# A change to a kernel

A Trainium2 kernel in raw Bass. Each change is traced through the code before it is run; then its result is given, and at the end why.

## The inputs

From the reference program:

~~~python
kernel_name = 'mk_conv_preact_d4_conv_nchw16_02b452'
~~~

The reference program's inputs, by name, type and shape:

~~~text
x: float32 [4, 16, 512, 512]
L0_conv_blk1_w1: float32 [1, 3, 5, 5]
L0_conv_blk1_b1: float32 [1]
L0_conv_blk1_w2: float32 [1, 3, 5, 5]
L0_conv_blk1_b2: float32 [1]
L0_conv_blk1_w3: float32 [1, 3, 5, 5]
L0_conv_blk1_b3: float32 [1]
L0_conv_blk1_a: float32 []
L0_conv_blk1_b: float32 []
L0_conv_blk1_c: float32 []
L0_conv_blk2_w1: float32 [1, 3, 5, 5]
L0_conv_blk2_b1: float32 [1]
L0_conv_blk2_w2: float32 [1, 3, 5, 5]
L0_conv_blk2_b2: float32 [1]
L0_conv_blk2_w3: float32 [1, 3, 5, 5]
L0_conv_blk2_b3: float32 [1]
L0_conv_blk2_a: float32 []
L0_conv_blk2_b: float32 []
L0_conv_blk2_c: float32 []
L1_conv_weight_int8: float32 [16, 16, 3, 3]
L1_conv_scale_weight: float32 [16]
L1_conv_bias: float32 [16]
L3_conv_w_real: float32 [16, 16, 3, 3]
L3_conv_w_imag: float32 [16, 16, 3, 3]
L3_conv_b_real: float32 [16]
L3_conv_b_imag: float32 [16]
~~~

## The kernel

This version passes the check below. Parts that the changes do not touch are left out, as marked.

~~~python
from contextlib import ExitStack
import numpy as np
import concourse.bass as bass
from concourse import mybir
F32 = mybir.dt.float32
F16 = mybir.dt.float16
ALU = mybir.AluOpType
ACT = mybir.ActivationFunctionType
AX = mybir.AxisListType
NB, NC, NH, NW = 4, 16, 512, 512
PAD = 8
PW = NW + 2 * PAD
RW = 2 * PW
DX = [-8, -4, -2, -1, 0, 1, 2, 4, 8]
GS = 32.0
YS = 1024.0
WS = 1024.0
NPIX = 2 * NH * NW
MAGIC = 12582912.0
def split16(a):
    hi = a.astype(np.float16)
    return hi, (a - hi.astype(np.float64)).astype(np.float16)
def constants():
# ... lines 24 to 27 left out
    for var, (start, out0) in enumerate([(0, 0), (56, 64), (NH - 32, NH - 16)]):
# ... lines 29 to 42 left out
    th = 2 * np.pi / NW
    for p in range(128):
        r, ch = p // 16, p % 16
# ... lines 46 to 66 left out
    for pi in range(2):
        for k in range(2):
            win = 2 * (128 * k + np.arange(128)) + pi
# ... lines 70 to 76 left out
    phi = np.zeros((48, 64, 128))
    for o in range(16):
        for r in range(8):
            hh = 8 * np.arange(64) + r
# ... lines 81 to 87 stand in the diff
    h = 128 * np.arange(4)[None, :] + np.arange(128)[:, None]
    hcs = np.zeros((128, 4, 32), np.float32)
    hcs[:, :, 0:3] = np.stack([np.ones((128, 4)), np.cos(th * h), np.sin(th * h)], 2)
# ... lines 91 to 98 left out
class Count:
    def __init__(self, sem):
        self.sem, self.n = sem, 0
    def add(self, inc):
        self.n += inc
        return (self, self.n)
class Queue:
    def __init__(self):
        self.ops, self.seen = [], {}
    def wait(self, *tokens):
        for t in tokens:
            if t is None:
                continue
            count, value = t
            if self.seen.get(id(count), 0) < value:
                self.seen[id(count)] = value
                self.ops.append(lambda e, s=count.sem, v=value: e.wait_ge(s, v))
    def do(self, fn, count=None, inc=1, waits=()):
        self.wait(*waits)
        if count is None:
            self.ops.append(fn)
            return None
        self.ops.append(lambda e: fn(e).then_inc(count.sem, inc))
        return count.add(inc)
# ... lines 123 to 125 left out
def build(nc, a, k, out):
    x = a["x"]
    xs = nc.dram_tensor("xs", (NB, NC // 2, NH, 2, RW), F16).ap()
    ys = nc.dram_tensor("ys", (NB, NC // 2, NH, 2, RW), F16).ap()
    x1 = nc.dram_tensor("x1", (NB, NH, NC, NW), F32).ap()
    x2 = nc.dram_tensor("x2", (NB, NH, NC, NW), F32).ap()
    x3 = nc.dram_tensor("x3", (NB, NH, NC, NW), F32).ap()
    mom = nc.dram_tensor("mom", (NB, 4, 3, NC, NW), F32).ap()
    def dram(t, off, ap):
        return bass.AP(tensor=t.tensor, offset=t.offset + off, ap=ap)
    top = ExitStack()
    with top:
        counts = []
        def count(name):
            counts.append(Count(top.enter_context(nc.semaphore(name))))
            return counts[-1]
        sp, act, dve, pool, pe = (Queue() for _ in range(5))
        queues = {"sp": sp, "act": act, "dve": dve, "pool": pool, "pe": pe}
        ch = {n: count("step_" + n) for n in queues}
        last = [None]
        def step(name, fn):
            last[0] = queues[name].do(fn, ch[name], 16 if name == "sp" else 1, [last[0]])
            return last[0]
        def barrier():
            tokens = [(c, c.n) for c in counts if c.n]
            for q in queues.values():
                q.wait(*tokens)
            last[0] = None
# ... lines 154 to 156 left out
        def sb(ctx, name, shape, dt):
            return ctx.enter_context(nc.sbuf_tensor(name, shape, dt))
        def ps(ctx, name, shape, dt=F32):
            return ctx.enter_context(nc.psum_tensor(name, shape, dt))
        ones = sb(top, "ones", [128, 128], F32)
        pt = sb(top, "pt", [128, 64], F32)
        wc = sb(top, "wc", [128, 2, 2, 3, 9, 32], F16)
        cscale = sb(top, "cscale", [128, 2], F32)
        cbias = sb(top, "cbias", [128, 2], F32)
# ... lines 166 to 199 left out
        def weights0(ctx):
# ... lines 201 to 206 left out
            c2 = sb(ctx, "c2", [128, 16], F32)
            s0 = sb(ctx, "s0", [128, 2, 2], F32)
            tf = sb(ctx, "tf", [128, 3, 9, 32], F32)
# ... lines 210 to 216 stand in the diff
                for d, nm in enumerate("abc"):
                    sp.do(lambda e, d=d, blk=blk, pre=pre: e.dma_start(wd[:, blk, d, :], a[f"{pre}w{d + 1}"].rearrange("a k y x -> (a k y) x")), wl, 16)
                    sp.do(lambda e, d=d, blk=blk, nm=nm, pre=pre: e.dma_start(pv[:, blk, d:d + 1], dram(a[pre + nm], 0, [[0, 128], [1, 1]])), wl, 16)
                    sp.do(lambda e, d=d, blk=blk, pre=pre: e.dma_start(pv[:, blk, 3 + d:4 + d], dram(a[f"{pre}b{d + 1}"], 0, [[0, 128], [1, 1]])), wl, 16)
            sp.do(lambda e: e.dma_start(emb[:, :, :], k["emb"]), wl, 16)
# ... lines 222 to 227 stand in the diff
                        step("dve", lambda e, blk=blk, d=d, to=to, fr=fr, n=n: e.tensor_scalar(
                            we[:, blk, d, to:to + n], wd[:, blk, d, fr:fr + n], pv[0:15, blk, d:d + 1], None, ALU.mult))
            for d in range(3):
                step("pe", lambda e, d=d: e.matmul(p1[0:27, 0:18], emb[:, d, :], we[:, :, d, :], start=d == 0, stop=d == 2))
# ... lines 232 to 242 stand in the diff
            step("pe", lambda e: e.matmul(p1[:, 32:34], ones[0:27, :], c2[0:27, 13:15], start=True, stop=True))
            for blk in range(2):
                inverse(p1[:, 32 + blk:33 + blk], c2, s0[:, blk, :])
                sc = GS if blk == 0 else YS
# ... lines 247 to 249 left out
                dve.wait(t3)
# ... lines 251 to 257 left out
        def weights13(ctx, psum):
# ... lines 259 to 297 left out
            def part0():
                pe.wait(loaded)
                step("pe", lambda e: e.matmul(p1[:, 0:432], rep[:, :], w16[:, :, :].rearrange("p j n -> p (j n)"), start=True, stop=True))
            def part1():
                dve.wait(loaded)
# ... lines 303 to 328 left out
            def part3():
# ... lines 330 to 348 left out
                tt(vm[:, 1], vf[:, :, :], vm[:, 0], ALU.subtract)
                ts(blhs[:, :], blhs[:, :], sv[0:2, 0:1], ALU.mult, GS, ALU.mult)
                ts(sv[:, 1:2], sv[:, 1:2], 1.0 / GS)
            def apart(fn):
                def run():
                    other, last[0] = last[0], chain[0]
                    fn()
                    chain[0], last[0] = last[0], other
                return run
            yield [apart(fn) for fn in (part0, part1, part2, part3)]
        def norm_input(ctx):
            xin = [sb(ctx, f"a_x{i}", [128, 2, 2048], F32) for i in range(2)]
            h = sb(ctx, "a_hl", [128, 8, 2, PW], F16)
            st = sb(ctx, "a_st", [128, 8, 6], F32)
            m = sb(ctx, "a_mv", [128, 1, 2], F32)
            mm = sb(ctx, "a_mr", [128, 2], F32)
            p1 = ps(ctx, "a_p", [128, 512])
            ld = [count(f"a_ld{i}") for i in range(2)]
            sd = count("a_sd")
            a_hi, a_lo, a_bn, a_g, a_pad = (count("a_" + n) for n in ("hi", "lo", "bn", "g", "pad"))
            lo_t, hi_t, g_t, xs_t, tok = {}, {}, {}, {}, {}
            d = f_t[0][:, 0:1]
            def load(i):
                b, g = divmod(i, 8)
                src = x[b, 2 * g:2 * g + 2].rearrange("c (p r) w -> p c (r w)", r=4)
                tok[i] = sp.do(lambda e: e.dma_start(xin[i % 2][:, :, :], src), ld[i % 2], 16, [lo_t.get(i - 2)])
# ... lines 375 to 377 left out
            def v0(i):
                for j in range(8):
                    t = dve.do(lambda e, j=j: e.bn_stats(st[:, j, :], xin[i % 2][:, j // 4, 512 * (j % 4):512 * (j % 4) + 512]), a_bn, 1, [tok[i]])
                last[0] = t
                step("dve", lambda e: e.bn_aggr(m[:, 0, :], st[:, :, :].rearrange("p a b -> p (a b)")))
            def p0(i):
                step("pe", lambda e: e.matmul(p1[:, 0:1], ones[:, :], m[:, :, 0], start=True, stop=True))
            def v1(i):
                step("dve", lambda e: e.tensor_scalar(mm[:, 0:1], p1[:, 0:1], 1.0 / 128, None, ALU.mult))
                step("dve", lambda e: e.tensor_tensor(d, m[:, :, 0], mm[:, 0:1], ALU.subtract))
                step("dve", lambda e: e.scalar_tensor_tensor(d, d, d, m[:, :, 1], ALU.mult, ALU.add))
            def p1_(i):
                step("pe", lambda e: e.matmul(p1[:, 1:2], ones[:, :], d, start=True, stop=True))
            def v2(i):
                step("dve", lambda e: e.tensor_scalar(f_t[1][:, 0:1], p1[:, 1:2], 1.0 / 128, None, ALU.mult))
                root(f_t[1][:, 0:1], rstd[:, 0:1], 1, eps5)
                t = step("dve", lambda e: e.tensor_scalar(mm[:, 1:2], rstd[:, 0:1], GS, None, ALU.mult))
                xv = xin[i % 2][:, :, :].rearrange("p c n -> p (c n)")
                g_t[i] = dve.do(lambda e: e.tensor_scalar(xv, xv, mm[:, 0:1], mm[:, 1:2], ALU.subtract, ALU.mult), a_g, 1, [t])
                last[0] = g_t[i]
            def s2(i):
                xr, (hi, lo) = views(i)
                hi_t[i] = act.do(lambda e: e.activation(hi, xr, ACT.Copy), a_hi, 1, [g_t[i], (sd, sd.n) if sd.n else None])
            def v3(i):
                xr, (hi, lo) = views(i)
                lo_t[i] = dve.do(lambda e: e.tensor_tensor(lo, xr, hi, ALU.subtract), a_lo, 1, [hi_t[i]])
            def s3(i):
                hv = h[:, :, :, :].rearrange("p r l w -> p (r l) w")
                pool.do(lambda e: e.tensor_copy(hv[:, :, 0:PAD], hv[:, :, 2 * PAD:PAD:-1]), a_pad, 1, [lo_t[i]])
                t = pool.do(lambda e: e.tensor_copy(hv[:, :, PAD + NW:PW], hv[:, :, PW - PAD - 2:PW - 2 * PAD - 2:-1]), a_pad, 1)
# ... lines 408 to 577 stand in the diff
            for b in range(NB):
                step("dve", lambda e, b=b: e.tensor_tensor(tmp[:, 8 * b:8 * b + 8], tab[:, 8 * b:8 * b + 8], pt[:, 8:16], ALU.mult))
            return step("dve", lambda e: e.tensor_reduce(dst, tmp[:, 0:32].rearrange("p (b g) -> p b g", g=8), AX.X, ALU.add))
        @phase
        def _(ctx):
# ... lines 583 to 588 left out
            qr = sb(ctx, "d_qr", [128, 4], F32)
            qb = sb(ctx, "d_qb", [128, 4], F32)
            p1 = ps(ctx, "d_p", [128, 512])
            pp = ps(ctx, "d_pp", [128, 4, 512])
            G = 5
            NG = 17
            NXD = 4
            xin = [sb(ctx, f"d_x{i}", [128, G, NW], F32) for i in range(NXD)]
            qt = [sb(ctx, f"d_q{i}", [128, G, NW + 2], F16) for i in range(2)]
            tq = [sb(ctx, f"d_t{i}", [128, NW], F32) for i in range(3)]
            te = [sb(ctx, f"d_e{i}", [128, NW], F32) for i in range(3)]
            st = [sb(ctx, f"d_st{i}", [128, 85, 6], F32) for i in range(2)]
            mv = sb(ctx, "d_mv", [128, 4, 3, 2], F32)
            ld = [count(f"d_ld{i}") for i in range(NXD)]
# ... lines 603 to 632 left out
            NI = NB * NG
            x_t, pe_t, ev_t, q_t, o_t = {}, {}, {}, {}, {}
            agg_t = {}
            def load(i):
                b, g = divmod(i, NG)
                src = dram(x1[b], 6 * G * g * NC * NW, [[NW, 128], [6 * NC * NW, G], [1, NW]])
                return sp.do(lambda e: e.dma_start(xin[i % NXD][:, :, :], src), ld[i % NXD], 16,
                             [(sd[i % NXD], sd[i % NXD].n) if i >= NXD else None, x_t.get(G * (i - NXD + 1) - 1)])
# ... lines 641 to 655 stand in the diff
                pe.wait(q_t[n], ev_t.get(n - 4))
                for dx in range(3):
                    for wl in range(2):
                        pe_t[i] = pe.do(lambda e, dx=dx, wl=wl: e.matmul(
# ... lines 660 to 662 left out
            def add(n):
                i, w_ = divmod(n, G)
                b, g = divmod(i, NG)
                xi, e3, pg = xin[i % NXD], te[n % 3], pp[:, n % 4, :]
                xw = xi[:, w_, :]
# ... lines 668 to 670 left out
                if w_ == G - 1:
                    base = x2[b]
# ... lines 673 to 679 left out
            def measure(n):
                i, w_ = divmod(n, G)
                b, g = divmod(i, NG)
                s, xw = st[b % 2], xin[i % NXD][:, w_, :]
                x_t[n] = dve.do(lambda e: e.bn_stats(s[:, G * g + w_, :], xw), d_bn, 1, [o_t[n], agg_t.get(b - 2)])
                if (g, w_) == (NG - 1, G - 1):
# ... lines 686 to 705 stand in the diff
            w8 = pt[:, 16:24]
            rhs = f_t[0]
            step("dve", lambda e: e.tensor_scalar(own_v[:, :, :], mv[:, :, 0, :], pt[:, 24:25], None, ALU.mult))
# ... lines 709 to 724 left out
            barrier()
        @phase
        def _(ctx):
# ... lines 728 to 737 stand in the diff
            mv3 = sb(ctx, "e_mv", [128, 64, 2], F32)
            pv = ps(ctx, "e_pv", [128, 4, 512])
            po = ps(ctx, "e_po", [128, 3, 512])
            pm = ps(ctx, "e_pm", [128, 512])
            ld = [count(f"e_ld{i}") for i in range(NXE)]
            sd = [count(f"e_sd{i}") for i in range(NXE)]
            ms = [count(f"e_ms{i}") for i in range(2)]
            e_g, e_hi, e_lo, e_pv, e_vh, e_vl, e_po, e_x, e_bn, e_pm, e_mo = (
                count("e_" + n) for n in ("g", "hi", "lo", "pv", "vh", "vl", "po", "xx", "bn", "pm", "mo"))
            step("sp", lambda e: e.dma_start(band[:, :], k["band"]))
            step("sp", lambda e: e.dma_start(hcs[:, :, :], k["hcs"]))
            step("dve", lambda e: e.scalar_tensor_tensor(nb[:, :], mean[:, 0:32], -1.0, rstd[:, 0:32], ALU.mult, ALU.mult))
            for q_ in (pe, act):
# ... lines 751 to 757 stand in the diff
                return sp.do(lambda e: e.dma_start(xin[i % NXE][:, :, :], src), ld[i % NXE], 16,
                             [(sd[i % NXE], sd[i % NXE].n) if i >= NXE else None, bn_t.get(i - NXE)])
            def cols(j):
                return max(0, 128 * j - 8), min(512, 128 * j + 136)
            tok = {z: load(z) for z in range(4)}
# ... lines 763 to 770 left out
            def first(i):
                h, v = hl[i % 3], vl[i % 2]
                for wb in range(4):
                    n = 4 * i + wb
                    pg = pv[:, n % 4, :]
                    pe.wait(lo_t[i], pv_t.get(n - 4))
                    for hb in range(4):
                        c0, c1 = cols(hb)
                        for l in range(2):
                            t = pe.do(lambda e, pg=pg, hb=hb, l=l, wb=wb, c0=c0, c1=c1: e.matmul(
                                pg[:, c0:c1], h[:, l, hb, 128 * wb:128 * wb + 128], band[:, c0 - 128 * hb + 8:c1 - 128 * hb + 8],
                                start=(hb == 0 and l == 0), stop=(hb == 3 and l == 1), skip_group_check=True),
                                e_pv if (hb, l) == (3, 1) else None)
                    if wb == 3:
# ... lines 785 to 790 stand in the diff
            def second(i):
                b, c = divmod(i, NC)
                xi, v, s = xin[i % NXE], vl[i % 2], st[i % 2]
# ... lines 794 to 800 stand in the diff
                            t = pe.do(lambda e, pg=pg, hb=hb, l=l, wb=wb, c0=c0, c1=c1: e.matmul(
                                pg[:, c0:c1], v[:, l, wb, 128 * hb:128 * hb + 128], band[:, c0 - 128 * wb + 8:c1 - 128 * wb + 8],
                                start=(wb == 0 and l == 0), stop=(wb == 3 and l == 1), skip_group_check=True),
                                e_po if (wb, l) == (3, 1) else None)
# ... lines 805 to 811 left out
            def third(i):
                b, c = divmod(i, NC)
                xi = xin[i % NXE]
                pe.wait(x_t[4 * i + 3], mo_t.get(i - 1))
# ... lines 816 to 821 left out
                dst = dram(x3, (b * NH * NC + c) * NW, [[NC * NW, 128], [128 * NC * NW, 4], [1, NW]])
# ... lines 823 to 838 left out
            barrier()
# ... lines 840 to 851 left out
            barrier()
        @phase
        def _(ctx):
            fm = sb(ctx, "f_m", [128, 2, 4], F32)
            fr = sb(ctx, "f_r", [128, 2, 4], F32)
            one = sb(ctx, "f_one", [128, 1], F32)
            NXF = 10
            xin = [sb(ctx, f"f_x{i}", [128, NW], F32) for i in range(NXF)]
# ... lines 860 to 864 left out
            mt = [sb(ctx, f"f_mt{i}", [128, 2, 6, 128], F16) for i in range(2)]
            mw = [sb(ctx, f"f_mw{i}", [128, 2, 96], F32) for i in range(2)]
            mwh = [sb(ctx, f"f_mwh{i}", [128, 2, 96], F16) for i in range(2)]
            kk = [sb(ctx, f"f_kk{i}", [128, 18], F32) for i in range(2)]
# ... lines 869 to 875 stand in the diff
            kp = ps(ctx, "f_kp", [128, 512])
# ... lines 877 to 882 stand in the diff
            dve.wait(fc_t)
            step("dve", lambda e: e.memset(one[:, :], 1.0))
            step("dve", lambda e: e.tensor_scalar(ci[:, :, :, :], cs[:, :, :, :], sv[:, 1:2], None, ALU.mult))
# ... lines 886 to 890 left out
            for q_ in (dve, pe, act, pool):
                q_.wait(ready)
            items = [("sum", b, 0) for b in range(NB)] + [("row", b, ht) for ht in range(64) for b in range(NB)]
            NI = len(items)
            hl_free, gT_free, qh_free, tp_free, qp_free, kp_free, g_t, hi_t = ({} for _ in range(8))
            k_t, y_t, t_t, p_t, add_t, o_t = ({} for _ in range(6))
            lo_t, gT_t, ql_t, mt_t, mt_free, e_t, mw_free = ({} for _ in range(7))
            def load(i):
                kind, b, ht = items[i]
                if kind == "sum":
                    src = dram(mom[b], 0, [[NW, 48], [48 * NW, 4], [1, NW]])
                    return sp.do(lambda e: e.dma_start(sx[:, b, :, :], src), sl[b], 16)
                src = dram(x3[b], 128 * ht * NW, [[NW, 128], [1, NW]])
                return sp.do(lambda e: e.dma_start(xin[i % NXF][:, :], src), ld[i % NXF], 16,
                             [(sd[i % NXF], sd[i % NXF].n) if sd[i % NXF].n else None])
            tok = {}
# ... lines 907 to 944 left out
            def turn(i):
# ... lines 946 to 948 left out
                pe.wait(lo_t[i], tp_free.get(i - 2))
# ... lines 950 to 956 left out
            def hilbert(i):
                n = rows_of(i)
                T, qq = gT[i % 2], qh[i % 3]
                pe.wait(gT_t[i], qp_free.get(i - 1))
# ... lines 961 to 971 left out
            def mix(i):
# ... lines 973 to 979 left out
                pe.wait(ql_t[i], lo_t[i], mt_t[ht] if kind == "row" else None, kp_free.get(i - 1))
# ... lines 981 to 1003 left out
                    return t
                extra = []
# ... lines 1006 to 1012 stand in the diff
                pe.wait(t_t.get(i - 1))
                tc = product(1, 2, 3)
# ... lines 1015 to 1019 left out
                for z in range(2):
                    y_t[i] = act.do(lambda e, z=z: e.activation(a0[0:n, z], P[0:n, 0, 256 * z:256 * z + 256], ACT.Identity,
                                                                bias=k_[0:n, 16 + z:17 + z], scale=inv), f_y0_, 1, [t0, k_t[i], o_t.get(i - 2)])
                p_t[i] = (tc, ts_)
            def waves(i):
                kind, b, ht = items[i]
# ... lines 1026 to 1036 left out
            def finish(i):
                kind, b, ht = items[i]
                n = rows_of(i)
                a0, a1, xi = y0[i % 2], t1[i % 2], xin[i % NXF]
# ... lines 1041 to 1049 stand in the diff
                          sd[i % NXF], 16, [t])
                o_t[i] = t
            for z in range(NB + 5):
                tok[z] = load(z)
# ... lines 1054 to 1075 left out
            barrier()
        blk = top.enter_context(nc.Block())
# ... lines 1078 to 1108 left out
~~~

## The check

Each version is built for the chip and then run in the instruction-level simulator with its race detector on. The run must end, and the outputs must be finite and agree with the reference within bounds. A version can fail by a data race, a semaphore race, a deadlock, NaN or inf, wrong values, a read of memory that it has not written, or a refusal by the build. The simulator fills memory that was never written with NaN and refuses most reads of bytes that still belong to an earlier tile.

## Change 1, to the kernel above

~~~diff
--- before.py
+++ after.py
@@ -81,7 +81,8 @@
             phi[o, :, r * 16 + o] = -16
             phi[16 + o, :, r * 16 + o] = -16 * np.cos(th * hh)
             phi[32 + o, :, r * 16 + o] = -16 * np.sin(th * hh)
-    c["phi"] = np.stack(split16(phi), 1)
+    hi, lo = split16(phi)
+    c["phi"] = np.concatenate([hi, hi, lo[16:48]])
     c["id16"] = np.eye(128, dtype=np.float16)
     c["id32"] = np.eye(128, dtype=np.float32)
     c["band"] = (np.abs(np.arange(144)[None, :] - 8 - np.arange(128)[:, None]) <= 8).astype(np.float16)
@@ -210,7 +211,6 @@
             p1 = ps(ctx, "p1", [128, 512])
             p3 = ps(ctx, "p3", [128, 3, 2, 512])
             wl = count("w0_ld")
-            step("dve", lambda e: e.memset(ones[:, :], 1.0))
             step("dve", lambda e: e.memset(we[:, :, :, :], 0.0))
             for blk in range(2):
                 pre = f"L0_conv_blk{blk + 1}_"
@@ -222,6 +222,7 @@
             loaded = sp.do(lambda e: e.dma_start(sel[:, :, :, :], k["sel"]), wl, 16)
             yield
             dve.wait(loaded)
+            pe.wait(loaded)
             for blk in range(2):
                 for d, runs in enumerate([[(2, 0, 5)], [(1, 0, 2), (4, 2, 1), (6, 3, 2)], [(0, 0, 2), (4, 2, 1), (7, 3, 2)]]):
                     for to, fr, n in runs:
@@ -232,11 +233,13 @@
             step("dve", lambda e: e.tensor_copy(cc[:, :, :].rearrange("p b d -> p (b d)"), p1[0:27, 0:18]))
             ready = last[0]
             for var in range(3):
+                yield
                 for col in range(32):
                     t3 = pe.do(lambda e, var=var, col=col: e.matmul(
                         p3[:, var, col // 16, 18 * (col % 16):18 * (col % 16) + 18], sel[:, var, col, :],
                         cc[:, :, :].rearrange("p b d -> p (b d)"), start=True, stop=True),
                         ch["pe"] if (var, col) == (2, 31) else None, 1, [ready])
+            yield t3
             for blk in range(2):
                 step("dve", lambda e, blk=blk: e.tensor_tensor(c2[0:27, 4:13], cc[:, blk, :], cc[:, blk, :], ALU.mult))
                 step("dve", lambda e, blk=blk: e.tensor_reduce(c2[0:27, 13 + blk:14 + blk], c2[0:27, 4:13], AX.X, ALU.add))
@@ -408,170 +411,199 @@
                 b, g = divmod(i, 8)
                 dst = xs[b, g].rearrange("(p r) c w -> p (r c w)", r=4)
                 xs_t[i] = sp.do(lambda e: e.dma_start(dst, h[:, :, :, :].rearrange("p r l w -> p (r l w)")), sd, 16, [t])
-            return xs_t, ((v0, p0), (v1, p1_), (v2, s2), (v3, s3)), load, p1
+            return xs_t, ((v0, p0), (v1, p1_), (v2, s2), (v3, s3)), load, p1, xin, lo_t
         x1min = sb(top, "x1min", [128, 64], F32)
         x1max = sb(top, "x1max", [128, 64], F32)
         mv1 = sb(top, "mv1", [128, 32, 2], F32)
-        def block(blk, src, xs_t=None, stages=None, load_x=None, parts=None):
-            with ExitStack() as ctx:
-                n_ = f"c{blk}_"
-                win = [sb(ctx, f"{n_}w{i}", [128, 16, RW], F16) for i in range(3)]
-                tt_ = [sb(ctx, f"{n_}t{i}", [128, 512], F32) for i in range(3)]
-                ld = [count(f"{n_}ld{i}") for i in range(3)]
-                sd = [count(f"{n_}sd{i}") for i in range(2)]
-                c_pe, c_act, c_hi, c_lo, c_pad = (count(n_ + n) for n in ("pe", "act", "hi", "lo", "pad"))
-                pp = ps(ctx, n_ + "p", [128, 4, 512])
-                if blk == 0:
-                    yt = [sb(ctx, f"{n_}y{i}", [128, 4, 2, PW], F16) for i in range(2)]
-                    for z in (0, 1, 2, 3):
-                        stages[z][0](1), stages[z][1](1)
-                    load_x(3)
-                    for z in (0, 1):
-                        stages[z][0](2), stages[z][1](2)
-                else:
-                    xt = [sb(ctx, f"{n_}x{i}", [128, 4, 512], F32) for i in range(2)]
-                    xd = [count(f"{n_}xd{i}") for i in range(2)]
-                    st = sb(ctx, n_ + "st", [128, 8, 6], F32)
-                NU = NB * 16
-                pe_t, ev_t, out_t = {}, {}, {}
-                agg = [None]
-                def load(u):
-                    b, pq = divmod(u, 16)
-                    p, half = divmod(pq, 2)
-                    buf, c = win[u % 3], ld[u % 3]
-                    waits = [pe_t.get(u - 3)]
-                    if blk == 0:
-                        waits += [xs_t[8 * b + g] for g in range(max(0, p - 1), min(8, p + 2))]
-                    for j in range(4):
-                        chn = 2 * p - 1 + j
-                        chn = 1 if chn < 0 else (NC - 2 if chn >= NC else chn)
-                        base = src[b, chn // 2, :, chn % 2, :]
-                        one = (0, 0) if half == 0 else (NH - 32, 15)
-                        r0, k0 = (8, 1) if half == 0 else (16 * 16 - 8, 0)
-                        dst = buf[32 * j:32 * j + 32, :, :]
-                        sp.do(lambda e, dst=dst, base=base, r0=r0, k0=k0: e.dma_start(
-                            dst[:, k0:k0 + 15, :], dram(base, 2 * r0 * RW, [[2 * RW, 32], [32 * RW, 15], [1, RW]])), c, 16, waits)
-                        t = sp.do(lambda e, dst=dst, base=base, one=one: e.dma_start(
-                            dst[:, one[1], :], dram(base, 2 * one[0] * RW, [[2 * RW, 32], [1, RW]])), c, 16)
-                    return t
-                def rows(t, u, j, m, row, chan):
-                    b, pq = divmod(u, 16)
-                    p, half = divmod(pq, 2)
-                    return dram(t, b * NC * NH * NW + (2 * p + m) * chan + (256 * half + 16 * j) * row,
-                                [[row, 16], [64 * row, 4], [1, NW]])
-                tok = {0: load(0), 1: load(1)}
-                for u in range(NU):
-                    if blk == 1 and u + 2 < NU:
-                        tok[u + 2] = load(u + 2)
-                    half = u % 2
-                    nxt = (u + 1) // 2 + 2
-                    buf = win[u % 3]
-                    if blk == 1:
-                        xw = xt[u % 2]
-                        for j, m in ((j, m) for j in range(4) for m in range(2)):
-                            xtok = sp.do(lambda e, xw=xw, u=u, j=j, m=m: e.dma_start(
-                                xw[32 * j + m:32 * j + 32:2, :, :], rows(x, u, j, m, NW, NH * NW)), xd[u % 2], 16,
-                                [(sd[u % 2], sd[u % 2].n) if u >= 2 else None])
-                    for g in range(4):
-                        n = 4 * u + g
-                        pg = pp[:, n % 4, :]
-                        between = ()
-                        if blk == 0 and nxt < 8 * NB and g // 2 == half:
-                            between = stages[(g + 2) % 4]
-                            between[0](nxt)
-                        if blk == 0 and u in (1, 3) and g < 2:
-                            between = (None, parts[u - 1 + g])
-                            if g == 1:
-                                between[1]()
-                        pe.wait(tok[u], ev_t.get(n - 4))
-                        for di, dx in enumerate(DX):
-                            for ps_i, (wl, xl) in enumerate(((0, 0), (0, 1), (1, 0))):
-                                for j in range(4):
-                                    bk = 4 * g + j
-                                    var = 0 if (half, bk) == (0, 0) else (2 if (half, bk) == (1, 15) else 1)
-                                    op = (lambda e, pg=pg, j=j, wl=wl, xl=xl, var=var, di=di, dx=dx, ps_i=ps_i, bk=bk, buf=buf: e.matmul(
-                                        pg[32 * j:32 * j + 32, :], wc[:, blk, wl, var, di, :],
-                                        buf[:, bk, xl * PW + PAD + dx:xl * PW + PAD + dx + NW],
-                                        start=(di == 0 and ps_i == 0), stop=(di == 8 and ps_i == 2), tile_position=(0, 32 * j)))
-                                    fin = di == 8 and ps_i == 2 and j == 3
-                                    t = pe.do(op, c_pe if fin else None)
-                        if g == 3:
-                            pe_t[u] = t
-                        if between and between[0]:
-                            between[1](nxt)
-                        elif between and g == 0:
-                            between[1]()
-                        tl = tt_[n % 3]
-                        ev_t[n] = act.do(lambda e, tl=tl, pg=pg: e.activation(
-                            tl[:, :], pg, ACT.Tanh, bias=cbias[:, blk:blk + 1], scale=cscale[:, blk:blk + 1]), c_act, 1,
-                            [t, out_t.get(n - 3)])
-                        if blk == 0:
-                            y = yt[u % 2]
-                            hi, lo = y[:, g, 0, PAD:PAD + NW], y[:, g, 1, PAD:PAD + NW]
-                            th = dve.do(lambda e, hi=hi, tl=tl: e.tensor_scalar(hi, tl[:, :], YS, None, ALU.mult), c_hi, 1,
-                                        [ev_t[n], (sd[u % 2], sd[u % 2].n) if u >= 2 and g == 0 else None])
-                            out_t[n] = dve.do(lambda e, hi=hi, lo=lo, tl=tl: e.scalar_tensor_tensor(
-                                lo, tl[:, :], YS, hi, ALU.mult, ALU.subtract), c_lo, 1, [th])
-                        else:
-                            xg = xw[:, g, :]
-                            out_t[n] = dve.do(lambda e, xg=xg, tl=tl: e.tensor_tensor(xg, tl[:, :], xg, ALU.add), c_lo, 1, [ev_t[n], xtok])
-                            bt = dve.do(lambda e, xg=xg, g=g, half=half: e.bn_stats(st[:, 4 * half + g, :], xg), c_hi, 1, [out_t[n], agg[0]])
-                    if blk == 0:
-                        yv = y[:, :, :, :].rearrange("p r l w -> p (r l) w")
-                        pool.do(lambda e, hv=yv: e.tensor_copy(hv[:, :, 0:PAD], hv[:, :, 2 * PAD:PAD:-1]), c_pad, 1, [out_t[4 * u + 3]])
-                        pt_ = pool.do(lambda e, hv=yv: e.tensor_copy(hv[:, :, PAD + NW:PW], hv[:, :, PW - PAD - 2:PW - 2 * PAD - 2:-1]), c_pad, 1)
-                        b, pq = divmod(u, 16)
-                        yd = ys[b, pq // 2].rearrange("(q g j v) m w -> q j (v m) g w", q=2, g=4, j=4)[half]
-                        for j in range(4):
-                            sp.do(lambda e, y=y, yd=yd, j=j: e.dma_start(
-                                yd[j], y[32 * j:32 * j + 32].rearrange("p r l w -> p r (l w)")),
-                                sd[u % 2], 16, [pt_])
-                        if u + 2 < NU:
-                            tok[u + 2] = load(u + 2)
-                        if half == 0 and nxt + 2 < 8 * NB:
-                            load_x(nxt + 2)
-                    else:
-                        xa = xw[:, :, :].rearrange("p g w -> p (g w)")
-                        dve.do(lambda e, xa=xa, u=u: e.tensor_reduce(x1max[:, u:u + 1], xa, AX.X, ALU.max), c_hi, 1, [bt])
-                        dve.do(lambda e, xa=xa, u=u: e.tensor_reduce(x1min[:, u:u + 1], xa, AX.X, ALU.min), c_hi, 1, [bt])
-                        if half == 1:
-                            agg[0] = dve.do(lambda e, u=u: e.bn_aggr(mv1[:, u // 2, :], st[:, :, :].rearrange("p a b -> p (a b)")), c_hi, 1, [bt])
-                        for j, m in ((j, m) for j in range(4) for m in range(2)):
-                            sp.do(lambda e, xw=xw, u=u, j=j, m=m: e.dma_start(
-                                rows(x1, u, j, m, NC * NW, NW), xw[32 * j + m:32 * j + 32:2, :, :]), sd[u % 2], 16, [out_t[4 * u + 3]])
-                barrier()
         with ExitStack() as ctx:
-            xs_t, stages, load_x, psum = norm_input(ctx)
+            xs_t, stages, load_x, psum, xa, lo_t = norm_input(ctx)
             w13 = weights13(ctx, psum)
             next(w13)
+            NU = NB * 16
+            tt_ = [sb(ctx, f"c_t{i}", [128, 512], F32) for i in range(3)]
+            yt = [sb(ctx, f"c_y{i}", [128, 4, 2, PW], F16) for i in range(2)]
+            st = sb(ctx, "c_st", [128, 8, 6], F32)
+            ld = [count(f"c_ld{i}") for i in range(3)]
+            sd = [[count(f"c{k}_sd{i}") for i in range(2)] for k in range(2)]
+            xd = [count(f"c_xd{i}") for i in range(2)]
+            c_pe, c_act, c_hi, c_lo, c_pad = (count("c_" + n) for n in ("pe", "act", "hi", "lo", "pad"))
+            pe_t, ev_t, out_t, ys_t, tok, xtok, mm_t = {}, {}, {}, {}, {}, {}, {}
+            agg = [None]
+            dve.do(lambda e: e.memset(ones[:, :], 1.0))
             with ExitStack() as inner:
                 w0 = weights0(inner)
-                next(w0)
+                cell = [None]
+                def more():
+                    other, last[0] = last[0], cell[0]
+                    t = next(w0, None)
+                    cell[0], last[0] = last[0], other
+                    return t
                 load_x(0)
+                more()
                 load_x(1)
                 parts = next(w13)
-                next(w0)
-                for z in stages:
-                    z[0](0), z[1](0)
+                (v0, p0), (v1, p1), (v2, s2), (v3, s3) = stages
+                v0(0), p0(0), v1(0), p1(0)
+                more()
+                v2(0), s2(0)
+                more()
+                v3(0), s3(0)
                 load_x(2)
-                last[0] = None
-                drained = [(c, c.n) for c in ch.values() if c.n]
-                for q_ in (sp, act, pe, dve, pool):
-                    q_.wait(*drained)
-            block(0, xs, xs_t, stages, load_x, parts)
-        block(1, ys)
+                v0(1), p0(1), v1(1)
+                more()
+                p1(1), v2(1), s2(1)
+                sel_free = more()
+                v3(1), s3(1)
+                load_x(3)
+                v0(2), p0(2), v1(2), p1(2)
+                more()
+                drained = cell[0]
+            win = [sb(ctx, f"c_w{i}", [128, 16, RW], F16) for i in range(3)]
+            pp = ps(ctx, "c_p", [128, 4, 512])
+            def place(u):
+                blk, r = divmod(u, NU)
+                b, pq = divmod(r, 16)
+                return blk, b, pq // 2, pq % 2
+            def load(u):
+                blk, b, p, half = place(u)
+                src = ys if blk else xs
+                buf, c = win[u % 3], ld[u % 3]
+                near = range(max(0, p - 1), min(8, p + 2))
+                waits = [pe_t.get(u - 3)]
+                if blk:
+                    waits += [ys_t[16 * b + 2 * g + q] for g in near for q in range(2)]
+                else:
+                    waits += [xs_t[8 * b + g] for g in near]
+                if u < 3:
+                    waits += [sel_free if u == 0 else drained]
+                for j in range(4):
+                    chn = 2 * p - 1 + j
+                    chn = 1 if chn < 0 else (NC - 2 if chn >= NC else chn)
+                    base = src[b, chn // 2, :, chn % 2, :]
+                    one = (0, 0) if half == 0 else (NH - 32, 15)
+                    r0, k0 = (8, 1) if half == 0 else (16 * 16 - 8, 0)
+                    dst = buf[32 * j:32 * j + 32, :, :]
+                    sp.do(lambda e, dst=dst, base=base, r0=r0, k0=k0: e.dma_start(
+                        dst[:, k0:k0 + 15, :], dram(base, 2 * r0 * RW, [[2 * RW, 32], [32 * RW, 15], [1, RW]])), c, 16, waits)
+                    tok[u] = sp.do(lambda e, dst=dst, base=base, one=one: e.dma_start(
+                        dst[:, one[1], :], dram(base, 2 * one[0] * RW, [[2 * RW, 32], [1, RW]])), c, 16)
+            def rows(t, u, j, m, row, chan):
+                blk, b, p, half = place(u)
+                return dram(t, b * NC * NH * NW + (2 * p + m) * chan + (256 * half + 16 * j) * row,
+                            [[row, 16], [64 * row, 4], [1, NW]])
+            def xwin(u):
+                return xa[u % 2][:, 0, :].rearrange("p (g w) -> p g w", w=NW)
+            def load_res(u):
+                s = sd[1][u % 2]
+                waits = [mm_t.get(u - 2), (s, s.n) if s.n else lo_t[8 * NB - 2 + u % 2]]
+                for j, m in ((j, m) for j in range(4) for m in range(2)):
+                    xtok[u] = sp.do(lambda e, j=j, m=m: e.dma_start(
+                        xwin(u)[32 * j + m:32 * j + 32:2, :, :], rows(x, u, j, m, NW, NH * NW)), xd[u % 2], 16, waits)
+            def products(u, g):
+                blk, b, p, half = place(u)
+                n = 4 * u + g
+                pg, buf = pp[:, n % 4, :], win[u % 3]
+                pe.wait(tok[u], ev_t.get(n - 4))
+                for di, dx in enumerate(DX):
+                    for z, (wl, xl) in enumerate(((0, 0), (0, 1), (1, 0))):
+                        for j in range(4):
+                            bk = 4 * g + j
+                            var = 0 if (half, bk) == (0, 0) else (2 if (half, bk) == (1, 15) else 1)
+                            fin = (di, z, j) == (8, 2, 3)
+                            t = pe.do(lambda e, j=j, wl=wl, xl=xl, var=var, di=di, dx=dx, z=z, bk=bk: e.matmul(
+                                pg[32 * j:32 * j + 32, :], wc[:, blk, wl, var, di, :],
+                                buf[:, bk, xl * PW + PAD + dx:xl * PW + PAD + dx + NW],
+                                start=(di == 0 and z == 0), stop=(di == 8 and z == 2), tile_position=(0, 32 * j)),
+                                c_pe if fin else None)
+                if g == 3:
+                    pe_t[u] = t
+                tl = tt_[n % 3]
+                ev_t[n] = act.do(lambda e: e.activation(
+                    tl[:, :], pg, ACT.Tanh, bias=cbias[:, blk:blk + 1], scale=cscale[:, blk:blk + 1]), c_act, 1,
+                    [t, out_t.get(n - 3)])
+            def halves(u, g):
+                n, s = 4 * u + g, sd[0][u % 2]
+                y, tl = yt[u % 2], tt_[n % 3]
+                hi, lo = y[:, g, 0, PAD:PAD + NW], y[:, g, 1, PAD:PAD + NW]
+                th = dve.do(lambda e: e.tensor_scalar(hi, tl[:, :], YS, None, ALU.mult), c_hi, 1,
+                            [ev_t[n], (s, s.n) if u >= 2 and g == 0 else None])
+                out_t[n] = dve.do(lambda e: e.scalar_tensor_tensor(lo, tl[:, :], YS, hi, ALU.mult, ALU.subtract), c_lo, 1, [th])
+            def send_y(u):
+                blk, b, p, half = place(u)
+                y = yt[u % 2]
+                hv = y[:, :, :, :].rearrange("p r l w -> p (r l) w")
+                pool.do(lambda e: e.tensor_copy(hv[:, :, 0:PAD], hv[:, :, 2 * PAD:PAD:-1]), c_pad, 1, [out_t[4 * u + 3]])
+                t = pool.do(lambda e: e.tensor_copy(hv[:, :, PAD + NW:PW], hv[:, :, PW - PAD - 2:PW - 2 * PAD - 2:-1]), c_pad, 1)
+                yd = ys[b, p].rearrange("(q g j v) m w -> q j (v m) g w", q=2, g=4, j=4)[half]
+                for j in range(4):
+                    ys_t[u] = sp.do(lambda e, j=j: e.dma_start(yd[j], y[32 * j:32 * j + 32].rearrange("p r l w -> p r (l w)")),
+                                    sd[0][u % 2], 16, [t])
+            def total(u, g):
+                blk, b, p, half = place(u)
+                n, xw, tl = 4 * u + g, xwin(u), tt_[(4 * u + g) % 3]
+                out_t[n] = dve.do(lambda e: e.tensor_tensor(xw[:, g, :], tl[:, :], xw[:, g, :], ALU.add), c_lo, 1, [ev_t[n], xtok[u]])
+                return dve.do(lambda e: e.bn_stats(st[:, 4 * half + g, :], xw[:, g, :]), c_hi, 1, [out_t[n], agg[0]])
+            def send_x1(u, t):
+                blk, b, p, half = place(u)
+                r, xw = u - NU, xwin(u)
+                flat = xw.rearrange("p g w -> p (g w)")
+                dve.do(lambda e: e.tensor_reduce(x1max[:, r:r + 1], flat, AX.X, ALU.max), c_hi, 1, [t])
+                mm_t[u] = dve.do(lambda e: e.tensor_reduce(x1min[:, r:r + 1], flat, AX.X, ALU.min), c_hi, 1, [t])
+                if half == 1:
+                    agg[0] = dve.do(lambda e: e.bn_aggr(mv1[:, r // 2, :], st[:, :, :].rearrange("p a b -> p (a b)")), c_hi, 1, [t])
+                for j, m in ((j, m) for j in range(4) for m in range(2)):
+                    sp.do(lambda e, j=j, m=m: e.dma_start(
+                        rows(x1, u, j, m, NC * NW, NW), xw[32 * j + m:32 * j + 32:2, :, :]), sd[1][u % 2], 16,
+                        [out_t[4 * u + 3]])
+            load(0)
+            load(1)
+            pe.wait(drained)
+            act.wait(drained)
+            for u in range(2 * NU):
+                blk, b, p, half = place(u)
+                nxt = (u + 1) // 2 + 2
+                if blk and u + 2 < 2 * NU:
+                    load(u + 2)
+                for g in range(4):
+                    between = ()
+                    if nxt < 8 * NB and g // 2 == half:
+                        between = stages[(g + 2) % 4]
+                        between[0](nxt)
+                    if (u, g) == (2, 3):
+                        parts[1]()
+                    if (u, g) == (4, 3):
+                        parts[3]()
+                    products(u, g)
+                    if between:
+                        between[1](nxt)
+                    if (u, g) == (2, 2):
+                        parts[0]()
+                    if (u, g) == (3, 1):
+                        parts[2]()
+                    t = (total if blk else halves)(u, g)
+                if blk:
+                    send_x1(u, t)
+                else:
+                    send_y(u)
+                if NU <= u + 1 < 2 * NU:
+                    load_res(u + 1)
+                if not blk:
+                    load(u + 2)
+                if half == 0 and nxt + 2 < 8 * NB:
+                    load_x(nxt + 2)
+            barrier()
         chs = sb(top, "f_chs", [128, 2, 64], F32)
         cs = sb(top, "f_cs", [128, 2, 2, 256], F32)
         ci = sb(top, "f_ci", [128, 2, 2, 256], F32)
         hil = sb(top, "f_hil", [128, 2, 2, 2, 260], F16)
-        phi = sb(top, "f_phi", [48, 2, 64, 128], F16)
+        phi = sb(top, "f_phi", [128, 64, 128], F16)
         id16 = sb(top, "f_id", [128, 128], F16)
         bmov = sb(top, "f_bm", [2, 512], F32)
         fc = count("f_const")
         fc_t = sp.do(lambda e: e.dma_start(chs[:, :, :], k["chs"]), fc, 16)
         fc_t = sp.do(lambda e: e.dma_start(cs[:, :, :, :], dram(k["cs"], 0, [[0, 128], [1, 1024]])), fc, 16)
         fc_t = sp.do(lambda e: e.dma_start(hil[:, :, :, :, :], k["hil"]), fc, 16)
-        fc_t = sp.do(lambda e: e.dma_start(phi[:, :, :, :], k["phi"]), fc, 16)
+        fc_t = sp.do(lambda e: e.dma_start(phi[:, :, :], k["phi"]), fc, 16)
         fc_t = sp.do(lambda e: e.dma_start(id16[:, :], k["id16"]), fc, 16)
         fc_t = sp.do(lambda e: e.dma_start(bmov[:, :], k["bmov"].rearrange("a b c -> a (b c)")), fc, 16)
         def own(dst, tab, tmp):
@@ -641,15 +673,22 @@
             tok = {0: load(0), 1: load(1)}
             for q_ in (dve, pe, act, pool):
                 q_.wait(ready)
-            def quantise(n):
+            def scale_in(n):
                 i, w_ = divmod(n, G)
                 b = i // NG
-                t3, xw, qw = tq[n % 3], xin[i % NXD][:, w_, :], qt[i % 2][:, w_, 1:NW + 1]
-                t = act.do(lambda e: e.activation(t3[:, :], xw, ACT.Identity, bias=qb[:, b:b + 1], scale=qr[:, b:b + 1]),
-                           d_n, 1, [tok[i], q_t.get(n - 3)])
-                t = dve.do(lambda e: e.tensor_scalar(t3[:, :], t3[:, :], MAGIC, MAGIC + 127.0, ALU.add, ALU.min), d_q, 1, [t])
+                t3, xw, w = tq[n % 3], xin[i % NXD][:, w_, :], [tok[i], q_t.get(n - 3)]
+                if w_ == 2:
+                    n_t[n] = dve.do(lambda e: e.tensor_scalar(t3[:, :], xw, qr[:, b:b + 1], qb[:, b:b + 1], ALU.mult, ALU.add), d_q, 1, w)
+                else:
+                    n_t[n] = act.do(lambda e: e.activation(t3[:, :], xw, ACT.Identity, bias=qb[:, b:b + 1], scale=qr[:, b:b + 1]), d_n, 1, w)
+            def whole(n):
+                t3 = tq[n % 3]
+                r_t[n] = dve.do(lambda e: e.tensor_scalar(t3[:, :], t3[:, :], MAGIC, MAGIC + 127.0, ALU.add, ALU.min), d_q, 1, [n_t[n]])
+            def clip(n):
+                i, w_ = divmod(n, G)
+                t3, qw = tq[n % 3], qt[i % 2][:, w_, 1:NW + 1]
                 q_t[n] = dve.do(lambda e: e.tensor_scalar(qw, t3[:, :], MAGIC - 127.0, -MAGIC, ALU.max, ALU.add), d_q, 1,
-                                [t, pe_t.get(i - 2)])
+                                [r_t[n], pe_t.get(i - 2)])
             def convolve(n):
                 i, w_ = divmod(n, G)
                 qi, pg = qt[i % 2], pp[:, n % 4, :]
@@ -686,20 +725,23 @@
                     for z, (s0, s1) in enumerate(((0, 85), (0, 1), (84, 85))):
                         agg_t[b] = dve.do(lambda e, z=z, s0=s0, s1=s1: e.bn_aggr(
                             mv[:, b, z, :], s[:, s0:s1, :].rearrange("p a b -> p (a b)")), d_bn, 1, [x_t[n]])
-            c_t = {}
+            c_t, n_t, r_t = {}, {}, {}
             NT = G * NI
-            quantise(0)
-            for n in range(NT + 4):
-                if n + 1 < NT:
-                    quantise(n + 1)
-                if n < NT:
+            for n in range(-2, NT + 4):
+                if 0 <= n + 2 < NT:
+                    scale_in(n + 2)
+                if 0 <= n + 1 < NT:
+                    whole(n + 1)
+                if n >= 4:
+                    measure(n - 4)
+                if 0 <= n + 1 < NT:
+                    clip(n + 1)
+                if 0 <= n < NT:
                     convolve(n)
                 if 2 <= n < NT + 2:
                     add(n - 2)
-                if n >= 4:
-                    measure(n - 4)
                 i, w_ = divmod(n, G)
-                if w_ == 1 and i + 2 < NI:
+                if n >= 0 and w_ == 1 and i + 2 < NI:
                     tok[i + 2] = load(i + 2)
             barrier()
             own_v = sb(ctx, "d_own", [128, 4, 2], F32)
@@ -728,10 +770,11 @@
             band = sb(ctx, "e_band", [128, 144], F16)
             hcs = sb(ctx, "e_hcs", [128, 4, 32], F32)
             nb = sb(ctx, "e_nb", [128, 32], F32)
-            NXE = 6
+            NXE = 8
             xin = [sb(ctx, f"e_x{i}", [128, 4, NW], F32) for i in range(NXE)]
             gt = [sb(ctx, f"e_g{i}", [128, 4, NW], F32) for i in range(2)]
             hl = [sb(ctx, f"e_hl{i}", [128, 2, 4, NW], F16) for i in range(3)]
+            v0 = [sb(ctx, f"e_v0{i}", [128, NW], F32) for i in range(2)]
             vl = [sb(ctx, f"e_vl{i}", [128, 2, 4, NW], F16) for i in range(2)]
             st = [sb(ctx, f"e_st{i}", [128, 4, 6], F32) for i in range(2)]
             mo = [sb(ctx, f"e_mo{i}", [128, NW], F32) for i in range(2)]
@@ -751,7 +794,7 @@
                 q_.wait(last[0])
             NI = NB * NC
             lo_t, v_t, vlo_t, po_t, x_t, bn_t, pm_t, mo_t = ({} for _ in range(8))
-            pv_t = {}
+            pv_t, vlo0_t = {}, {}
             def load(i):
                 b, c = divmod(i, NC)
                 src = dram(x2, (b * NH * NC + c) * NW, [[NC * NW, 128], [128 * NC * NW, 4], [1, NW]])
@@ -785,6 +828,12 @@
                         v_t[i] = t
                     t1 = act.do(lambda e, pg=pg, wb=wb: e.activation(v[:, 0, wb, :], pg, ACT.Copy, scale=1.0 / 17), e_vh, 1,
                                 [t, po_t.get(i - 2)])
+                    if wb == 0:
+                        pv_t[n] = act.do(lambda e, pg=pg: e.activation(v0[i % 2][:, :], pg, ACT.Copy, scale=1.0 / 17), e_vh, 1,
+                                         [vlo0_t.get(i - 2)])
+                        vlo0_t[i] = pool.do(lambda e: e.tensor_tensor(v[:, 1, 0, :], v0[i % 2][:, :], v[:, 0, 0, :], ALU.subtract),
+                                            e_lo, 1, [pv_t[n]])
+                        continue
                     pv_t[n] = dve.do(lambda e, pg=pg, wb=wb: e.scalar_tensor_tensor(
                         v[:, 1, wb, :], pg, 1.0 / 17, v[:, 0, wb, :], ALU.mult, ALU.subtract), e_vl, 1, [t1])
                 vlo_t[i] = pv_t[4 * i + 3]
@@ -794,7 +843,7 @@
                 for hb in range(4):
                     n = 4 * i + hb
                     pg = po[:, n % 3, :]
-                    pe.wait(vlo_t[i], x_t.get(n - 3))
+                    pe.wait(vlo_t[i], vlo0_t[i], x_t.get(n - 3))
                     for wb in range(4):
                         c0, c1 = cols(wb)
                         for l in range(2):
@@ -869,7 +918,8 @@
             y0 = [sb(ctx, f"f_y0{i}", [128, 2, 256], F32) for i in range(2)]
             t1 = [sb(ctx, f"f_t1{i}", [128, 2, 256], F32) for i in range(2)]
             t2 = [sb(ctx, f"f_t2{i}", [128, 2, 256], F32) for i in range(2)]
-            et = sb(ctx, "f_et", [48, 4, 2, 512], F16)
+            et = sb(ctx, "f_et", [48, NB, 512], F16)
+            es = sb(ctx, "f_es", [128, NB, 512], F16)
             tp = ps(ctx, "f_tp", [128, 2, 1024], F16)
             qp = ps(ctx, "f_qp", [128, 2, 512])
             P = ps(ctx, "f_P", [128, 3, 512])
@@ -877,6 +927,7 @@
             ld = [count(f"f_ld{i}") for i in range(NXF)]
             sd = [count(f"f_sd{i}") for i in range(NXF)]
             sl = [count(f"f_sl{b}") for b in range(NB)]
+            se = [count(f"f_se{b}") for b in range(NB)]
             f_g, f_hi, f_lo, f_tp_, f_gt, f_qp_, f_qh_, f_ql, f_pe, f_kp_, f_k, f_y0_, f_tt, f_add, f_o, f_w, f_mt_ = (
                 count("f_" + n) for n in ("cg", "chi", "clo", "ctp", "cgt", "cqp", "cqh", "cql", "cpe", "ckp", "ck",
                                           "cy0", "ct", "cadd", "co", "cw", "cmt"))
@@ -1006,7 +1057,7 @@
                 pe.wait(y_t.get(i - 1))
                 if kind == "row":
                     pe.wait(e_t[b])
-                    extra = [(phi[:, wl, ht, :], et[:, b, l, :]) for l, wl in passes]
+                    extra = [(phi[:, ht, :], es[:, b, :])]
                     if ht == 0:
                         extra.append((blhs[:, :], bmov[:, :]))
                 t0 = product(0, 0, 1, extra)
@@ -1041,9 +1092,10 @@
                 if kind == "sum":
                     t = dve.do(lambda e: e.tensor_tensor(a0[0:n], a0[0:n], a1[0:n], ALU.add), f_o, 1, [add_t[i], y_t[i]])
                     av = a0[0:n].rearrange("p a i -> p (a i)")
-                    t = dve.do(lambda e: e.tensor_scalar(et[:, b, 0, :], av, 1.0 / 16, None, ALU.mult), f_o, 1, [t])
-                    t = dve.do(lambda e: e.scalar_tensor_tensor(et[:, b, 1, :], av, 1.0 / 16, et[:, b, 0, :], ALU.mult, ALU.subtract), f_o, 1, [t])
-                    e_t[b] = t
+                    t = dve.do(lambda e: e.tensor_scalar(es[0:48, b, :], av, 1.0 / 16, None, ALU.mult), f_o, 1, [t])
+                    t = dve.do(lambda e: e.scalar_tensor_tensor(et[:, b, :], av, 1.0 / 16, es[0:48, b, :], ALU.mult, ALU.subtract), f_o, 1, [t])
+                    sp.do(lambda e: e.dma_start(es[48:96, b, :], et[:, b, :]), se[b], 16, [t])
+                    e_t[b] = sp.do(lambda e: e.dma_start(es[96:128, b, :], es[16:48, b, :]), se[b], 16)
                 else:
                     t = dve.do(lambda e: e.tensor_tensor(par(xi[:, :]), a1[:, :, :], a0[:, :, :], ALU.add), f_o, 1, [add_t[i]])
                     sp.do(lambda e: e.dma_start(dram(out, b * NC * NH * NW + 8 * ht * NW, [[NW, 8], [NH * NW, 16], [1, NW]]), xi[:, :]),
~~~

### Trace

1. Hunks in order.
- `phi` becomes `concatenate([hi, hi, lo[16:48]])`, shape [128, 64, 128].
- The `ones` memset leaves `weights0`; `pe.wait(loaded)` and four yields are added.
- `norm_input` also returns `xin`, `lo_t`.
- `block(0)` and `block(1)` merge into one loop of 128 units with no barrier between them. `xa` is reused for the residual; `win` and `pp` are allocated after `inner` closes. New: `dve.do(memset(ones))`, `more()`, `sel_free`, `ys_t`, `mm_t`; `drained` becomes `cell[0]`.
- The `phi` tile and its DMA change shape.
- Phase d: `quantise` splits into `scale_in`, `whole`, `clip`; the loop starts at −2; `d_q` gets more increments.
- Phase e: `NXE` 6→8, new `v0`, a pool subtract on `e_lo`, an extra ACT copy on `e_vh`.
- Phase f: `et` reshaped, new `es`, semaphores `se[b]`, one stacked matmul.

2. Who writes `ones`, and what orders its first read? The writer is `dve.do(lambda e: e.memset(ones[:, :], 1.0))`. With `count is None`, `do` appends the op and returns no token, so nothing can wait on it directly. The old line was a `step`, and every later step chained behind it.

3. Trace from there.
- `load_x(0)` queues a DMA on sp.
- The first `more()` runs `step("dve", memset(we))` with `last[0] = cell[0] = None`. It increments `step_dve` to some value k; the token goes into `cell[0]`, and `last[0]` is restored.
- `v0(0)`: eight `bn_stats` wait on `tok[0]` (`a_ld0` ≥ 16) and increment `a_bn`; `last[0] = t`; `bn_aggr` waits `a_bn` ≥ 8 and increments `step_dve`.
- `p0(0)`: `matmul(p1[:, 0:1], ones[:, :], m[:, :, 0])` waits on that `step_dve` value.

PE thus waits on a DVE instruction issued eleven places after the memset. The Trainium skill, "PSUM — Partial Sum Buffer", states that the VectorE queue is strict FIFO and that a semaphore update attached to an engine instruction fires on its completion. The Trainium skill, "VectorE: DVE Perf Modes", warns that a same-engine read directly after a write can be stale, and that one intervening DVE op removes this. Here the reader is another engine, behind a semaphore and eleven further DVE ops. The passing matmul loop rests on the same ordering, with only the last matmul counted. The read appears ordered; whether the detector credits an uncounted op by a later count on its engine remains the risk.

4. Yields. Call 1 stops at the old yield. Call 2 runs the `we`/`cc` chain and stops at var 0. Calls 3 and 4 issue var 0 and var 1. Call 5 issues var 2 and returns `t3`, so `sel_free` is that token. Call 6 finishes, and `drained = cell[0]`. The var-2 matmul increments `ch["pe"]` through `Count.add` in PE program order, so token values remain monotone. `dve.wait(loaded)` uses the full `wl` total.

5. Do `win` and `pp` overwrite live `inner` tiles? `win[0]` is 16·1056·2 = 33792 bytes at the start of the freed range, and `load(0)` waits only on `sel_free`. The tiles `c2`, `s0`, `tf` are still used after `t3`. They are safe only if the tiles declared before them cover 33792 bytes; those declarations (lines 201 to 206) are left out. `load(1)` and `load(2)` wait on `drained`, as do `pe` and `act` before touching `pp`. PE's first convolution read of `wc` follows `pe.wait(drained)`.

6. Stage order for item 2: v0, p0, v1, p1 run before the loop. At u=0, `nxt`=2, half 0, g=0,1 give `stages[2]`, `stages[3]`, completing item 2. At u=1, `nxt`=3, g=2,3 give stages 0, 1. `load_x(4)` at the end of u=0 needs `lo_t[2]`, set at g=1. The last item, 31, finishes at u=58; `load_x(31)` is issued at u=54. `load(u+2)` at u=12 (unit 14, p=7) needs `xs_t[6..7]`; unit 16 (issued at u=14) needs `xs_t[8..9]`, and item 9 finishes at u=14 (`nxt`=9) before that load. No key is missing.

7. Crossing into block 1. `load(64)` is issued at u=62 and needs `ys_t[0..3]`, long set. `load(65)` is issued at u=63; at u=64 `load(66)`. `ys_t[u]` is the cumulative count of `sd[0][u%2]` after four DMAs. Could later increments satisfy it early? `send_y(u+2)` follows `halves(u+2, 0)`, which waits `(s, s.n)` for the whole earlier total, so groups do not overlap. `win[u%3]` reuse waits `pe_t[u-3]`; for block 1 the load of u+2 is issued at the top of u and waits `pe_t[u-1]`, already queued.

8. Residual window. `load_res(64)` waits `lo_t[30]` (last reader of `xin[0]`), `load_res(65)` waits `lo_t[31]`. `load_res(66)`, issued after `send_x1(65)`, waits `mm_t[64]` and `sd[1][0]` = 128. `mm_t` is a `c_hi` value after the `bn_stats` and max reduce on DVE. `bn_aggr` reads `st` after `t`; the next `bn_stats` waits `agg[0]`. The name `st` in `norm_input` is a separate closure tile. `tt_` reuse is closed by `out_t.get(n - 3)` across the boundary.

9. Phase d. `scale_in(n+2)` writes `tq[(n+2)%3]` and waits `q_t[n-1]`, set by `clip` one trip earlier. At n=−2, `scale_in(0)`; n=−1, `scale_in(1)`, `whole(0)`, `clip(0)`; n=0, `convolve(0)`. `scale_in(5)` at n=3 needs `tok[1]`; `scale_in(10)` at n=8 needs `tok[2]`, set at n=1. All `d_q` increments come from DVE. `measure(n-4)` needs `o_t[n-4]` from `add` two trips before. `load(i+2)` at n=5i+1 needs `x_t[5i-6]`, measured at n=5i−2. `clip(n+1)` looks up `pe_t[i-2]`, complete by then.

10. Phase e. `e_lo` gains pool increments. If `lo_t` is counted on `e_lo` from another engine, waits could be met by mixed increments; the lines producing `lo_t` (763 to 770) are left out. The pool op reads only SBUF, which is legal. It waits `pv_t[n]`, an `e_vh` value later than `t1`, hence also behind `po_t[i-2]`. `v0` reuse waits `vlo0_t[i-2]`; `second` waits `vlo0_t[i]`. Bank reuse waits `pv_t[n-4]`, for `wb == 0` now the last ACT read. SBUF in KiB: 64+16+24+4+16+4 = 128, plus top tiles of about 50, under 208.

11. Phase f. Stacked contraction: rows 0–47 hi·hi, 48–95 hi·lo, 96–127 lo[16:48]·hi[16:48]. `lo[0:16]` is zero because −16 is exact in fp16. The second DMA follows sp's wait on `t`, reads partitions 16–47 and writes 96–127, disjoint from the first DMA's 48–95. `e_t[b]` = 32 covers both. DVE operands start at partition 0.

12. No certain fault appears in the printed lines. Possible ones, by order met: the uncounted `ones` memset, `win[0]` over `inner` tiles, and `e_lo` sharing. The riskiest new access is `p0(0)` reading `ones`, closed by its wait on the `bn_aggr` step. A pass is forecast.

Verdict before the run: it passes the check (chance of passing: 62 in 100).

### Result

The version failed with a data race.

~~~text
PsumBankConflict: PSUM bank conflict (core 0): PE WRITE(a_p) and the earlier DVE READ(a_p) both use PSUM bank 0, partitions 0-31, and nothing orders them: the earlier instruction is DVE instruction #141 and engine PE is only synchronized with DVE instructions through #138.
Prior Instruction I-13904 : DVE TensorScalarPtr wait:S[step_pe]>=13 out=[dt.float32@f_t1_set:[[64, 128], [1, 1]]] in=[dt.float32@a_p_set+1:[[512, 128], [1, 1]], 0.0078125] op0=AluOpType.mult reverse0=False op1=AluOpType.bypass reverse1=False apply_transpose=False is_tensor_scalar_addr=False is_scalar_tensor_tensor=False is_tensor_tensor_scan=False negate_second_output=False  update:S[step_dve]++1
Current Instruction I-31081 :  PE Matmult wait:S[w13_ld]>=144 out=[dt.float32@a_p_set+16:[[512, 128], [1, 432]]] in=[dt.float32@w16_set:[[432, 16], [1, 432]], dt.float32@rep_set:[[128, 16], [1, 128]]] start_tensor_calc=True stop_tensor_calc=True tile_size=(32, 128) tile_position=(0, 0)  update:S[step_pe]++1
~~~

## Trying a fix

The message names two uses of bank 0: DVE #141, the read of `p1[:, 1:2]` that opens `v2(3)`, and PE's `part0` matmul. PE knows DVE only through #138, the end of `v1(3)`; `halves(1, 3)` takes #139 and #140. `v2(3)` is queued at (2, 0) and `parts[0]()` at (2, 2). `apart` swaps in `chain[0]`, so `part0` does not wait on `v2`. Before the change `s2` stood ahead of the group's `ev_t` and a full unit lay between. Now `s2(3)` follows `ev_t[8]`, and `products(2, 2)` waits only for `ev_t[6]`. PE has to wait for the main chain, whose last token is `g_t[3]`. Placed in `run`, the wait also covers any PE step in `part2` and in `part3`, which follows `v2(4)`.

~~~diff
--- before.py
+++ after.py
@@ -355,4 +355,5 @@
             def apart(fn):
                 def run():
+                    pe.wait(last[0])
                     other, last[0] = last[0], chain[0]
                     fn()
~~~

At (2, 2) `last[0]` is `g_t[3]`, whose waits lead back to the read #141, so the matmul comes after it. At (4, 3) it is `g_t[4]`. Both tokens come from DVE work queued earlier, which needs only earlier PE work, so no cycle of waits arises. No count or space changes. The risk is a second fault behind this one, most likely in the left-out users of `e_lo` or in the later phases. Chance of passing: 77 in 100.

The patched version passed the check.

The run confirms that the added order closes the bank conflict; the patched version was not run on a chip. The patch cures the fault. The wait is wider than the fault needs, since PE awaits the whole `g_t[3]` multiply and not only the read. For `part1` and `part2` the line adds nothing, as `g_t[3]` is already seen. Before `part3` it adds a wait for `g_t[4]`, whose need rests on left-out lines.

## Why change 1 failed

The rule comes from the Trainium skill, "PSUM — Partial Sum Buffer": two engines must be ordered by bank × quadrant, even on disjoint columns. In the passing kernel `parts[0]` ran at n=4 behind `ev_t[0]`, which ACT issued after `s2(2)`, and that waits `g_t[2]`, downstream of the read. An overlap on a chip would raise `PSUM_COLLISION` and could give wrong data (not run).

The trace in hindsight. No step visited the moved `parts` calls. Step 1 lists the new names of the merged loop and omits `if (u, g) == (2, 2): parts[0]()`. Step 6 ran the stage schedule only to conclude "No key is missing", and never asked which PSUM bank the stages share.

The printed code pointed to it: `norm_input` returns `p1` as `psum`, `weights13(ctx, psum)` takes it, `part0` is a PE matmul, and `apart` sets the norm chain's token aside. The old distance from `v2` to `parts[0]` was four groups, the new one is two.

Step 12's "No certain fault appears in the printed lines" holds only because the binding of `p1` in `weights13` is left out. Its list of possible faults omits this one, and its forecast of a pass is false. Two smaller statements also fail on recount, neither tied to the failure. Step 9 says that `q_t[n-1]` is set one trip earlier, but `clip(n-1)` runs at trip n−2, two trips earlier. Step 5 says that `load(0)` waits only on `sel_free`, but it also waits on `xs_t[0]` and `xs_t[1]`. The `ones` memset, `win[0]` over `inner` tiles and the `e_lo` sharing all stand unchanged in the patched version, which settles them for the simulator only.

To carry over. When a change moves a step that uses PSUM, or a step through which it was ordered, to another point of a pipelined loop, find the nearest uses, reads or writes, of the same bank and quadrants by other engines. Then follow the waits at the new point, with real indices, to see whether each such pair is ordered, since disjoint columns give no protection.
